# Row-phase pipeline of the key, value and query projections: how staged context tiles are named across trips

A Trainium2 kernel in Tile, reviewed for correctness before it was run.

## The reference

~~~python
import numpy as np
import jax
import jax.numpy as jnp
def _softmax(x, axis=-1):
    return jax.nn.softmax(x, axis=axis)
def _gelu(x):
    return jax.nn.gelu(x, approximate=True)
def _silu(x):
    return jax.nn.silu(x)
def _sigmoid(x):
    return jax.nn.sigmoid(x)
def _layernorm(x, axis=-1, eps=1e-05):
    m = jnp.mean(x, axis=axis, keepdims=True)
    v = jnp.var(x, axis=axis, keepdims=True)
    return (x - m) / jnp.sqrt(v + eps)
def _scatter_add(tgt, idx, src, axis=0):
    return tgt.at[idx].add(src)
def _segment_sum(src, seg, n):
    return jax.ops.segment_sum(src, seg, n)
kernel_name = 'mk_flamingo_gated_d1_seqx_r4_5f5b74'
def setup_inputs(seed: int=0):
    np.random.seed(seed)
    _w = jnp.asarray
    def _rec_inputs():
        import jax
        import jax.numpy as jnp
        _rk = jax.random.key(seed)
        x = 7.22e-05 + 1 * jax.random.normal(jax.random.fold_in(_rk, 1), (4, 512, 512), jnp.float32)
        _lenS = 512 - jax.random.randint(jax.random.fold_in(_rk, 7), (4,), 0, max(1, 512 // 4) + 1, jnp.int32)
        _lenS2 = 1024 - jax.random.randint(jax.random.fold_in(_rk, 8), (4,), 0, max(1, 1024 // 4) + 1, jnp.int32)
        _ctx_2048P = jax.random.normal(jax.random.fold_in(_rk, 11), (4, 16, 512), jnp.float32)
        _ctx_2048c = jax.random.dirichlet(jax.random.fold_in(_rk, 511), 0.3 * jnp.ones((16,), jnp.float32), (4, 1024))
        _ctx_2048t = jnp.einsum('bsk,bkd->bsd', _ctx_2048c, _ctx_2048P)
        _ctx_2048t = _ctx_2048t * jax.lax.rsqrt(jnp.mean(jnp.square(_ctx_2048t)) + 1e-12) * 0.953939
        ctx_2048 = -0.000514642 + 1.00011 * (_ctx_2048t + 0.3 * jax.random.normal(jax.random.fold_in(_rk, 611), (4, 1024, 512), jnp.float32))
        _g = jax.random.normal(jax.random.fold_in(_rk, 9001), (2, 1), jnp.float32)
        _g = jnp.sign(_g) * jnp.maximum(jnp.abs(_g), 1.0) + (_g == 0) * 1.0
        g_xattn = _g[0]
        g_ffn = _g[1]
        return (x, ctx_2048, g_xattn, g_ffn)
    x, ctx_2048, g_xattn, g_ffn = _rec_inputs()
    def _L0_xattn_setup():
        import jax, jax.numpy as jnp
        import numpy as np
        D_MODEL = 512
        NUM_HEADS = 16
        HEAD_DIM = D_MODEL // NUM_HEADS
        def _fq_sym(x, axis):
            s = jnp.max(jnp.abs(x), axis=axis, keepdims=True) / 127.0
            s = jnp.maximum(s, 1e-08)
            q = jnp.clip(jnp.round(x / s), -127.0, 127.0) * s
            return x + jax.lax.stop_gradient(q - x)
        def _fq_unsigned(x, axis):
            s = jnp.max(x, axis=axis, keepdims=True) / 255.0
            s = jnp.maximum(s, 1e-08)
            q = jnp.clip(jnp.round(x / s), 0.0, 255.0) * s
            return x + jax.lax.stop_gradient(q - x)
        key = jax.random.key(seed)
        ks = jax.random.split(key, 8)
        B, N, M, C = (2, 512, 128, D_MODEL)
        return {'x': jax.random.normal(ks[0], (B, N, C), jnp.float32), 'cond': jax.random.normal(ks[1], (B, M, C), jnp.float32), 'Wq': jax.random.normal(ks[2], (C, C), jnp.float32) * 0.02, 'bq': jnp.zeros((C,), jnp.float32), 'Wkv': jax.random.normal(ks[3], (C, 2 * C), jnp.float32) * 0.02, 'bkv': jnp.zeros((2 * C,), jnp.float32), 'Wp': jax.random.normal(ks[4], (C, C), jnp.float32) * 0.02, 'bp': jnp.zeros((C,), jnp.float32)}
    _L0_xattn_all = _L0_xattn_setup()
    _L0_xattn_in = {k: v for k, v in _L0_xattn_all.items() if k in ('Wq', 'bq', 'Wkv', 'bkv', 'Wp', 'bp')}
    del _L0_xattn_all
    def _L0_ffn_setup():
        import jax, jax.numpy as jnp
        import numpy as np
        EPS = 1e-05
        def rms_norm(x):
            return x * jax.lax.rsqrt(jnp.mean(x * x, axis=-1, keepdims=True) + EPS)
        def act_quant(x):
            scale = 127.0 / jnp.clip(jnp.max(jnp.abs(x), axis=-1, keepdims=True), 1e-05)
            q = jnp.clip(jnp.round(x * scale), -128.0, 127.0) / scale
            return x + jax.lax.stop_gradient(q - x)
        def weight_quant(w):
            scale = 1.0 / jnp.clip(jnp.mean(jnp.abs(w)), 1e-05)
            q = jnp.clip(jnp.round(w * scale), -1.0, 1.0) / scale
            return w + jax.lax.stop_gradient(q - w)
        def bitlinear158(x, w, b):
            xq = act_quant(rms_norm(x))
            wq = weight_quant(w)
            return jnp.einsum('bsd,od->bso', xq, wq) + b
        def layer_norm(x, g, b):
            mu = jnp.mean(x, axis=-1, keepdims=True)
            var = jnp.mean((x - mu) ** 2, axis=-1, keepdims=True)
            return (x - mu) * jax.lax.rsqrt(var + EPS) * g + b
        key = jax.random.key(seed)
        ks = jax.random.split(key, 3)
        d, inner = (512, 2048)
        x = jax.random.normal(ks[0], (4, 512, d), dtype=jnp.float32)
        w1 = jax.random.normal(ks[1], (inner, d), dtype=jnp.float32) * 0.02
        b1 = jnp.zeros((inner,), jnp.float32)
        ln_g = jnp.ones((inner,), jnp.float32)
        ln_b = jnp.zeros((inner,), jnp.float32)
        w2 = jax.random.normal(ks[2], (d, inner), dtype=jnp.float32) * 0.02
        b2 = jnp.zeros((d,), jnp.float32)
        return {'x': x, 'w1': w1, 'b1': b1, 'ln_g': ln_g, 'ln_b': ln_b, 'w2': w2, 'b2': b2}
    _L0_ffn_all = _L0_ffn_setup()
    _L0_ffn_in = {k: v for k, v in _L0_ffn_all.items() if k in ('w1', 'b1', 'ln_g', 'ln_b', 'w2', 'b2')}
    del _L0_ffn_all
    return {'x': x, 'ctx_2048': ctx_2048, 'g_xattn': g_xattn, 'g_ffn': g_ffn, 'L0_xattn_Wq': _L0_xattn_in['Wq'], 'L0_xattn_bq': _L0_xattn_in['bq'], 'L0_xattn_Wkv': _L0_xattn_in['Wkv'], 'L0_xattn_bkv': _L0_xattn_in['bkv'], 'L0_xattn_Wp': _L0_xattn_in['Wp'], 'L0_xattn_bp': _L0_xattn_in['bp'], 'L0_ffn_w1': _L0_ffn_in['w1'], 'L0_ffn_b1': _L0_ffn_in['b1'], 'L0_ffn_ln_g': _L0_ffn_in['ln_g'], 'L0_ffn_ln_b': _L0_ffn_in['ln_b'], 'L0_ffn_w2': _L0_ffn_in['w2'], 'L0_ffn_b2': _L0_ffn_in['b2']}
def reference(x, ctx_2048, g_xattn, g_ffn, L0_xattn_Wq, L0_xattn_bq, L0_xattn_Wkv, L0_xattn_bkv, L0_xattn_Wp, L0_xattn_bp, L0_ffn_w1, L0_ffn_b1, L0_ffn_ln_g, L0_ffn_ln_b, L0_ffn_w2, L0_ffn_b2):
    import jax
    import jax.numpy as jnp
    def _L0_xattn_ref(x, cond, Wq, bq, Wkv, bkv, Wp, bp):
        import jax, jax.numpy as jnp
        import numpy as np
        D_MODEL = 512
        NUM_HEADS = 16
        HEAD_DIM = D_MODEL // NUM_HEADS
        def _fq_sym(x, axis):
            s = jnp.max(jnp.abs(x), axis=axis, keepdims=True) / 127.0
            s = jnp.maximum(s, 1e-08)
            q = jnp.clip(jnp.round(x / s), -127.0, 127.0) * s
            return x + jax.lax.stop_gradient(q - x)
        def _fq_unsigned(x, axis):
            s = jnp.max(x, axis=axis, keepdims=True) / 255.0
            s = jnp.maximum(s, 1e-08)
            q = jnp.clip(jnp.round(x / s), 0.0, 255.0) * s
            return x + jax.lax.stop_gradient(q - x)
        B, N, C = x.shape
        H, hd = (NUM_HEADS, HEAD_DIM)
        q = (x @ Wq + bq).reshape(1, B * N, H, hd)
        kv = (cond @ Wkv + bkv).reshape(1, -1, 2, H, hd)
        k, v = (kv[:, :, 0], kv[:, :, 1])
        scale = 1.0 / np.sqrt(hd).astype(np.float32)
        q = jnp.transpose(q * scale, (0, 2, 1, 3))
        k = jnp.transpose(k, (0, 2, 1, 3))
        v = jnp.transpose(v, (0, 2, 1, 3))
        q = _fq_sym(q, axis=-1)
        k = _fq_sym(k, axis=-1)
        v = _fq_sym(v, axis=2)
        attn = jnp.einsum('bhqd,bhkd->bhqk', q, k)
        attn = jax.nn.softmax(attn.astype(jnp.float32), axis=-1)
        attn = _fq_unsigned(attn, axis=-1)
        out = jnp.einsum('bhqk,bhkd->bhqd', attn, v)
        out = jnp.transpose(out, (0, 2, 1, 3)).reshape(B, N, C)
        return out @ Wp + bp
    def _L0_ffn_ref(x, w1, b1, ln_g, ln_b, w2, b2):
        import jax, jax.numpy as jnp
        import numpy as np
        EPS = 1e-05
        def rms_norm(x):
            return x * jax.lax.rsqrt(jnp.mean(x * x, axis=-1, keepdims=True) + EPS)
        def act_quant(x):
            scale = 127.0 / jnp.clip(jnp.max(jnp.abs(x), axis=-1, keepdims=True), 1e-05)
            q = jnp.clip(jnp.round(x * scale), -128.0, 127.0) / scale
            return x + jax.lax.stop_gradient(q - x)
        def weight_quant(w):
            scale = 1.0 / jnp.clip(jnp.mean(jnp.abs(w)), 1e-05)
            q = jnp.clip(jnp.round(w * scale), -1.0, 1.0) / scale
            return w + jax.lax.stop_gradient(q - w)
        def bitlinear158(x, w, b):
            xq = act_quant(rms_norm(x))
            wq = weight_quant(w)
            return jnp.einsum('bsd,od->bso', xq, wq) + b
        def layer_norm(x, g, b):
            mu = jnp.mean(x, axis=-1, keepdims=True)
            var = jnp.mean((x - mu) ** 2, axis=-1, keepdims=True)
            return (x - mu) * jax.lax.rsqrt(var + EPS) * g + b
        h = jax.nn.silu(bitlinear158(x, w1, b1))
        h = jax.nn.gelu(h, approximate=False)
        h = layer_norm(h, ln_g, ln_b)
        return bitlinear158(h, w2, b2)
    x = x + jnp.tanh(g_xattn[0]) * _L0_xattn_ref(_layernorm(x, axis=-1), ctx_2048, L0_xattn_Wq, L0_xattn_bq, L0_xattn_Wkv, L0_xattn_bkv, L0_xattn_Wp, L0_xattn_bp)
    x = x + jnp.tanh(g_ffn[0]) * _L0_ffn_ref(_layernorm(x, axis=-1), L0_ffn_w1, L0_ffn_b1, L0_ffn_ln_g, L0_ffn_ln_b, L0_ffn_w2, L0_ffn_b2)
    return x
_drawn_inputs = setup_inputs
def setup_inputs(seed=0):
    import zlib
    import numpy as np
    out = dict(_drawn_inputs(seed))
    spreads = {'L0_xattn_bq': (0.0, 2.0),
     'L0_xattn_bkv': (0.0, 0.1),
     'L0_xattn_bp': (0.0, 0.1),
     'L0_ffn_b1': (0.0, 0.1),
     'L0_ffn_ln_g': (1.0, 0.2),
     'L0_ffn_ln_b': (0.0, 0.1),
     'L0_ffn_b2': (0.0, 0.1)}
    factors = {'L0_xattn_Wq': 4.249}
    for name, (base, spread) in spreads.items():
        noise = np.random.default_rng([zlib.crc32(name.encode()), seed]).standard_normal(out[name].shape)
        drawn = base * np.exp(spread * noise) if base else spread * noise
        out[name] = jnp.asarray(drawn.astype(out[name].dtype))
    for name, factor in factors.items():
        out[name] = (out[name] * factor).astype(out[name].dtype)
    return out
~~~

## The kernel before

This version read memory that it had not written, or went out of bounds:

~~~text
RuntimeError: Attempt to read data for sbuf tensor cT_246 (id: 57) accessed memory that's partially uninitialized
~~~

Parts that the change does not touch are left out, as marked.

~~~python
import math
from collections import defaultdict
from contextlib import ExitStack
from functools import partial
import concourse.bass as bass
import concourse.tile as tile
from concourse import mybir
from concourse._compat import with_exitstack
from concourse.masks import make_identity
F32 = mybir.dt.float32
BF16 = mybir.dt.bfloat16
F16 = mybir.dt.float16
I16 = mybir.dt.int16
U8 = mybir.dt.uint8
I32 = mybir.dt.int32
AF = mybir.ActivationFunctionType
ALU = mybir.AluOpType
AX = mybir.AxisListType
PSUM = bass.MemoryType.PSUM
DRAM = bass.MemoryType.DRAM
P = 128
EPS = 1e-5
MAGIC = 12582912.0
LN255 = math.log(255.0)
INT_STEP = 2.0**-24
# ... lines 26 to 46 left out
):
# ... lines 48 to 51 left out
    NQ, C = x.shape
    NK = cond.shape[0]
    H, HD = 16, 32
    INNER = w1.shape[0]
    QT, KT, CC, IC = NQ // P, NK // P, C // P, INNER // P
    HPG = P // HD
    NG = H // HPG
    QSCALE = 1.0 / math.sqrt(HD)
    def row(v, width):
        return v.rearrange("(a w) -> a w", a=1).broadcast_to([P, width])
    keep = ctx.enter_context(tc.tile_pool(name="keep", bufs=1))
    dram = ctx.enter_context(tc.tile_pool(name="dram", bufs=1, space=DRAM))
    ident = keep.tile([P, P], F32, name="ident")
    make_identity(nc, ident)
    ident_b = keep.tile([P, P], BF16, name="ident_b")
    nc.vector.tensor_copy(ident_b, ident)
    ones = keep.tile([P, P], F32, name="ones")
    nc.vector.memset(ones, 1.0)
    eps = keep.tile([P, 1], F32, name="eps")
    nc.vector.memset(eps, EPS)
    c128 = keep.tile([P, 1], F32, name="c128")
    nc.vector.memset(c128, 128.0)
    ln255 = keep.tile([P, 1], F32, name="ln255")
    nc.vector.memset(ln255, LN255)
    tg1 = keep.tile([P, 1], F32, name="tg1")
    nc.sync.dma_start(tg1, row(g_xattn, 1))
    tg2 = keep.tile([P, 1], F32, name="tg2")
# ... lines 79 to 81 left out
    sq = keep.tile([P, QT, H], F32, name="sq")
    nsq = keep.tile([P, QT, H], F32, name="nsq")
    sv = keep.tile([P, NG], F32, name="sv")
    isv = keep.tile([P, NG], F32, name="isv")
    bv = keep.tile([P, NG], F32, name="bv")
    rowsum = keep.tile([P, QT, H], F32, name="rowsum")
    KB = 512
    q4d = dram.tile([NQ, HPG * C], BF16, name="q4d")
    k4d = dram.tile([NK // HPG, HPG * C], BF16, name="k4d")
    skd = dram.tile([H, NK], F32, name="skd")
    VB = 4
    cTd = [dram.tile([P, CC, VB * P], F32, name=f"cTd{n}") for n in range(KT // VB)]
    vtd = [dram.tile([P, NK], F32, name=f"vtd{g}") for g in range(NG)]
    TG = 4
    ods = [dram.tile([C, TG * P], F32, name=f"od{n}") for n in range(QT // TG)]
    w1q = dram.tile([INNER, C], BF16, name="w1q")
    w2q = dram.tile([C, INNER], F16, name="w2q")
    ws = keep.tile([P, 2], F32, name="ws")
    iws = keep.tile([P, 2], F32, name="iws")
    def rstd_of(pool, var, scale=1.0):
        r = pool.tile([P, 1], F32, tag="rstd", name="rstd")
        nc.scalar.activation(r, var, AF.Sqrt, bias=eps, scale=scale)
        nc.vector.reciprocal(r, r)
        return r
    def stats_of(pool, t, n):
        st = pool.tile([P, n // 512, nc.vector.BN_STATS_DIM], F32, tag=f"st{n}", name="st")
        for i in range(n // 512):
            nc.vector.bn_stats(st[:, i, :], t[:, i * 512 : (i + 1) * 512])
        mv = pool.tile([P, nc.vector.BN_AGGR_DIM], F32, tag="mv", name="mv")
        nc.vector.bn_aggr(mv, st)
        return mv
    def round_to(dst, src):
        nc.vector.tensor_scalar(dst, src, MAGIC, MAGIC, ALU.add, ALU.subtract)
    NR = 9
    wp_sb = keep.tile([P, CC, C], F32, name="wp_sb")
    vecs = {}
    for name in ("bp", "b2"):
        vecs[name] = keep.tile([P, C], F32, name=f"{name}_sb")
    b1r = keep.tile([NR, INNER], BF16, name="b1r")
    def load_for_ffn(pool):
        nc.sync.dma_start(wp_sb, wp.rearrange("(c p) n -> p c n", p=P))
        for name, v, tg in (("bp", bp, tg1), ("b2", b2, tg2)):
            nc.sync.dma_start(vecs[name], row(v, C))
        bf = pool.tile([1, INNER], F32, tag="wt", name="bf")
        nc.sync.dma_start(bf, b1.rearrange("(a w) -> a w", a=1))
        return bf
    def vectors_for_ffn(bf, pool):
        for name, tg in (("bp", tg1), ("b2", tg2)):
            nc.gpsimd.tensor_scalar(vecs[name], vecs[name], tg, 0.0, ALU.mult, ALU.add)
        for n in range(3):
            part = pool.tile([1, INNER], BF16, tag="wi", name="part")
            nc.gpsimd.tensor_copy(part, bf)
            if n < 2:
                nc.gpsimd.tensor_tensor(bf, bf, part, ALU.subtract)
            for a in range(3):
                nc.gpsimd.dma_start(b1r[3 * a + n : 3 * a + n + 1, :], part)
    def key_tile(n):
        a, b = divmod(n, HPG)
        return (a // HPG * HPG + b) * HPG + a % HPG
    at_tile = {key_tile(n): n for n in range(KT)}
    right = partial(tc.tile_pool, side="right")
    flex = ctx.enter_context(right(name="flex", bufs=1))
    vqp = ctx.enter_context(right(name="vq", bufs=2))
    ah = ctx.enter_context(right(name="ah", bufs=2))
    fs = ctx.enter_context(tc.tile_pool(name="fs", bufs=2))
    def view(t, at, shape, dtype):
        n = math.prod(shape) * mybir.dt.size(dtype)
        v = t[:, at : at + n].bitcast(dtype)
        return v.rearrange("p (a b) -> p a b", a=shape[0]) if len(shape) == 2 else v
    KIB = 1024
    fx = flex.tile([P, 21 * KIB], U8, name="fx")
    class Ring:
        def __init__(self, *views):
            self.views, self.n = views, 0
        def next(self):
            self.n += 1
            return self.views[(self.n - 1) % len(self.views)]
    def ring(t, at, shape, dtype, n):
        size = math.prod(shape) * mybir.dt.size(dtype)
        return Ring(*(view(t, at + k * size, shape, dtype) for k in range(n)))
    vqs = {}
    heads = {}
    PIECES = 8
    def load_piece(h, n):
        if h not in heads:
            heads[h] = (
                ah.tile([P, 1, NK // HPG], BF16, name="kT"),
                ah.tile([P, NK], F32, name="skb"),
                ah.tile([P, 1, NQ], BF16, name="qT"),
            )
        kT, skb, qT = heads[h]
        if n in (2, 3):
            a = (n - 2) * NK // 2
            nc.sync.dma_start(
                skb[:, a : a + NK // 2],
                skd[h : h + 1, a : a + NK // 2].broadcast_to([P, NK // 2]),
            )
            return
        dst, src, n = (kT, k4d, n) if n < 2 else (qT, q4d, n - 4)
        a = n * KB
        nc.sync.dma_start_transpose(
            dst[:, :, a : a + KB], src[a : a + KB, h * P : (h + 1) * P]
        )
    def value_scale(g, vmx):
        nc.vector.tensor_reduce(
            sv[:, g : g + 1], vmx, AX.X, ALU.max, apply_absolute_value=True
        )
        nc.vector.tensor_scalar(
            sv[:, g : g + 1], sv[:, g : g + 1], 1.0 / 127.0, 1e-8, ALU.mult, ALU.max
        )
        nc.vector.reciprocal(isv[:, g : g + 1], sv[:, g : g + 1])
    def value_integers(vi, g, vt):
        nc.scalar.activation(vi, vt, AF.Identity, scale=isv[:, g : g + 1])
        return vi
    def values_by_key(vh, g, j, vi):
        nc.gpsimd.tensor_copy(vh, vi)
        if g not in vqs:
            vqs[g] = vqp.tile([P, KT, P], F16, name="vq")
        nc.sync.dma_start_transpose(vqs[g][:, j * VB : (j + 1) * VB, :], vh)
    def projection_step(g):
        nc.gpsimd.tensor_scalar(
            wp_sb[:, g, :], wp_sb[:, g, :], sv[:, g : g + 1], 1.0 / INT_STEP, ALU.mult, ALU.mult
        )
    def integers(pool, f, scale):
        f3 = f.rearrange("p (h d) -> p h d", d=HD)
        amax = pool.tile([P, H], F32, tag="amax", name="amax")
        nc.vector.tensor_reduce(amax, f3, AX.X, ALU.max, apply_absolute_value=True)
        nc.vector.tensor_scalar(scale, amax, 1.0 / 127.0, 1e-8, ALU.mult, ALU.max)
        inv = pool.tile([P, H], F32, tag="inv", name="inv")
        nc.vector.reciprocal(inv, scale)
        nc.vector.tensor_tensor(f3, f3, inv.unsqueeze(2).to_broadcast([P, H, HD]), ALU.mult)
    def transposed(t, psum, tT):
        pt = psum.tile([P, CC, P], F32, tag="tr", name="tr")
        for c in range(CC):
            nc.tensor.transpose(pt[:, c, :], t[:, c * P : (c + 1) * P], ident)
        nc.scalar.copy(tT, pt)
        return tT
    def values_weight(g):
        return wkv[:, C + g * P : C + (g + 1) * P].rearrange("(c p) n -> p c n", p=P)
    def heads3(ap):
        return ap.rearrange("p (h d) -> p h d", d=HD)
    with tc.tile_pool(name="pw", bufs=1) as pw, tc.tile_pool(
        name="pp", bufs=2
    ) as pp, tc.tile_pool(name="pl", bufs=3) as pl, tc.tile_pool(
        name="wr", bufs=2
    ) as wr, tc.tile_pool(name="ps", bufs=2, space=PSUM) as ps:
        WP = C // P
        wabs = pw.tile([P, 2, 2 * WP], F32, name="wabs")
        pieces = []
        def weight_piece(n, i, mats):
            v = mats[n].rearrange("(a p) c -> p a c", p=P)
            k = v.shape[1] // WP
            return v[:, i * k : (i + 1) * k, :], k
        def piece_load(j):
            n, i = divmod(j, WP)
            src, k = weight_piece(n, i, (w1, w2))
            wt = wr.tile([P, INNER], F32, name="wt")
            nc.sync.dma_start(wt.rearrange("p (a c) -> p a c", a=k), src)
            pieces.append(wt)
        def piece_sum(j):
            n, i = divmod(j, WP)
            wt = pieces.pop(0)
            for half in range(2):
                w_h = wt[:, half * INNER // 2 : (half + 1) * INNER // 2]
                at = 2 * i + half
                nc.scalar.activation(w_h, w_h, AF.Abs, accum_out=wabs[:, n, at : at + 1])
        def weight_scales():
            part = pw.tile([P, 2], F32, name="part")
            nc.vector.tensor_reduce(part, wabs, AX.X, ALU.add)
            tot = ps.tile([P, 2], F32, tag="mm", name="tot")
            nc.tensor.matmul(tot, ones, part, start=True, stop=True)
            nc.vector.tensor_scalar(ws, tot, 1.0 / (C * INNER), 1e-5, ALU.mult, ALU.max)
            nc.vector.reciprocal(iws, ws)
        def piece_ternary(j):
            n, i = divmod(j, WP)
            wt = pieces.pop(0)
            nc.scalar.activation(wt.bitcast(I32), wt, AF.Identity, scale=iws[:, n : n + 1])
            wi = wr.tile([P, INNER], (BF16, F16)[n], tag="wi", name="wi")
            nc.gpsimd.tensor_scalar(wi, wt.bitcast(I32), 1.0, -1.0, ALU.min, ALU.max)
            pieces.append(wi)
        def piece_store(j):
            n, i = divmod(j, WP)
            dst, k = weight_piece(n, i, (w1q, w2q))
            nc.sync.dma_start(dst, pieces.pop(0).rearrange("p (a c) -> p a c", a=k))
        wk_sb = [pw.tile([P, C], F32, name=f"wk{c}_sb") for c in range(CC)]
        wv_sb = pw.tile([P, CC, P], F32, name="wv_sb")
        wq_sb = pw.tile([P, CC, C], F32, name="wq_sb")
        bk_sb = pw.tile([P, C], F32, name="bk_sb")
        bq_sb = pw.tile([P, C], F32, name="bq_sb")
        skall = pw.tile([P, H, KT], F32, name="skall")
        vt = view(fx, 0, (KT // VB, VB * P), F32)
        vmx = pw.tile([P, KT // VB], F32, name="vmx")
        LEAD, END = 8, 4
        order = [("k", t) for t in range(LEAD)]
        for t in range(QT - END):
            a = LEAD + 2 * t
            order += [("q", t), ("k", a), ("k", a + 1)]
        order += [("q", t) for t in range(QT - END, QT)]
        assert len(order) == KT + QT
        rows_in, turned = {}, {}
        rows4 = {}
        def load_rows(i):
            kind, t = order[i]
            rows_in[i] = pl.tile([P, C], F32, tag="in", name="in")
            src, n = (cond, key_tile(t)) if kind == "k" else (x, t)
            nc.sync.dma_start(rows_in[i], src[n * P : (n + 1) * P, :])
        def normalise(i):
            xt = rows_in[i]
            mv = stats_of(pp, xt, C)
            r = rstd_of(pp, mv[:, 1:2])
            nc.vector.tensor_scalar(xt, xt, mv[:, 0:1], r, ALU.subtract, ALU.mult)
        def turn_rows(i):
            kind, t = order[i]
            if kind == "q":
                tT = pp.tile([P, CC, P], F32, tag="tT", name="xT")
            else:
                if t % VB == 0:
                    rows4["cT"] = pp.tile([P, CC, VB * P], F32, name="cT")
                tT = rows4["cT"][:, :, t % VB * P : (t % VB + 1) * P]
            turned[i] = transposed(rows_in.pop(i), ps, tT)
        def project_rows(i):
            kind, t = order[i]
            tT = turned.pop(i)
            acc = ps.tile([P, C], F32, tag="mm", name=f"{kind}acc")
            for c in range(CC):
                nc.tensor.matmul(
                    acc,
                    tT[:, c, :],
                    wk_sb[c] if kind == "k" else wq_sb[:, c, :],
                    start=(c == 0),
                    stop=(c == CC - 1),
                )
            if kind == "k" and t % VB == VB - 1:
                vacc = ps.tile([P, VB * P], F32, tag="v", name="vacc")
                for c in range(CC):
                    nc.tensor.matmul(
                        vacc, wv_sb[:, c, :], rows4["cT"][:, c, :],
                        start=(c == 0), stop=(c == CC - 1),
                    )
                nc.scalar.activation(vt[:, t // VB, :], vacc, AF.Identity, bias=bv[:, 0:1])
            return acc
        def quantise_rows(i, acc):
            kind, t = order[i]
            f = pp.tile([P, C], F32, tag="f", name="f")
            if kind == "k":
                nc.vector.tensor_tensor(f, acc, bk_sb, ALU.add)
                integers(pp, f, skall[:, :, key_tile(t)])
                if t % HPG == 0:
                    rows4["k"] = pp.tile([P, H, HPG, HD], BF16, name="rows4k")
                round_to(rows4["k"][:, :, t % HPG, :], heads3(f))
                if t % VB == VB - 1:
                    nc.vector.tensor_reduce(
                        vmx[:, t // VB : t // VB + 1], vt[:, t // VB, :], AX.X, ALU.max,
                        apply_absolute_value=True,
                    )
            else:
                nc.vector.scalar_tensor_tensor(f, acc, QSCALE, bq_sb, ALU.mult, ALU.add)
                integers(pp, f, sq[:, t, :])
                r4 = rows4["q", t] = pp.tile([P, H, HPG, HD], BF16, name="rows4q")
                round_to(r4[:, :, 0, :], heads3(f))
                nc.gpsimd.tensor_scalar(nsq[:, t, :], sq[:, t, :], -1.0, 0.0, ALU.mult, ALU.add)
        def spread_rows(i):
            kind, t = order[i]
            if kind == "q":
                r4 = rows4["q", t]
                nc.scalar.copy(
                    r4[:, :, 1:, :], r4[:, :, 0:1, :].to_broadcast([P, H, HPG - 1, HD])
                )
        def store_rows(i):
            kind, t = order[i]
            if kind == "q":
                nc.sync.dma_start(
                    q4d[t * P : (t + 1) * P, :],
                    rows4.pop(("q", t)).rearrange("p h r d -> p (h r d)"),
                )
            elif t % HPG == HPG - 1:
                j = t // HPG
                nc.sync.dma_start(
                    k4d[j * P : (j + 1) * P, :],
                    rows4["k"].rearrange("p h r d -> p (h r d)"),
                )
        def store_turned(i):
            kind, t = order[i]
            if kind == "k" and t % VB == VB - 1:
                nc.sync.dma_start(cTd[t // VB], rows4["cT"])
        def key_scales():
            pt = ps.tile([P, CC, P], F32, tag="tr", name="skp")
            for c in range(CC):
                a = c * HPG
                nc.tensor.transpose(
                    pt[:, c, :], skall[:, a : a + HPG, :].rearrange("p h t -> p (h t)"), ident
                )
            skT = pp.tile([P, CC, P], F32, tag="tT", name="skT")
            nc.scalar.copy(skT, pt)
            nc.sync.dma_start(skd.rearrange("(c a) (t n) -> (a t) c n", c=CC, n=P), skT)
            value_scale(0, vmx)
        extra = defaultdict(list)
        extra[0] += [partial(nc.sync.dma_start, wv_sb, values_weight(0))]
        extra[1] += [
            partial(nc.sync.dma_start, bv, bkv[C:].rearrange("(g p) -> p g", p=P)),
        ]
        extra[3] += [
            partial(nc.sync.dma_start, wq_sb, wq.rearrange("(c p) n -> p c n", p=P)),
            partial(nc.sync.dma_start, bq_sb, row(bq, C)),
        ]
        extra[4] += [partial(nc.vector.tensor_scalar, bq_sb, bq_sb, QSCALE, None, ALU.mult)]
        for j in range(8):
            extra[6 + 2 * j].append(partial(piece_load, j))
            extra[8 + 2 * j].append(partial(piece_sum, j))
            extra[24 + 2 * j + j // 2].append(partial(piece_load, j))
            extra[26 + 2 * j + j // 2].append(partial(piece_ternary, j))
            extra[28 + 2 * j + j // 2].insert(0, partial(piece_store, j))
        extra[23] += [weight_scales]
        def ffn_load():
            pieces.append(load_for_ffn(wr))
        extra[22].append(ffn_load)
        extra[23].append(lambda: vectors_for_ffn(pieces.pop(0), wr))
        LASTK = KT + QT - END - 1
        for n in range(4):
            extra[LASTK + 1 + n].append(partial(load_piece, 0, n))
        with tc.manual_schedule():
            load_rows(0)
            for c in range(CC):
                nc.scalar.dma_start(wk_sb[c], wkv[c * P : (c + 1) * P, :C])
            nc.sync.dma_start(bk_sb, row(bkv[:C], C))
            for i in range(1, 4):
                load_rows(i)
            turn_rows(0)
            n = len(order)
            for i in range(n + 2):
                if i + 4 < n:
                    load_rows(i + 4)
                if i + 1 < n:
                    turn_rows(i + 1)
                if 0 <= i - 1 < n:
                    spread_rows(i - 1)
                if i + 2 < n and order[i + 2][0] == "q":
                    normalise(i + 2)
                if i < n:
                    acc = project_rows(i)
                    store_turned(i)
                    quantise_rows(i, acc)
                if i == LASTK + 1:
                    key_scales()
                if 0 <= i - 2 < n:
                    store_rows(i - 2)
                for f in extra.pop(i, ()):
                    f()
            assert not extra
            for m in range(4):
                load_piece(0, 4 + m)
            projection_step(0)
    CHUNKS = ((0, 1536), (1536, 1536), (3072, 1024))
    late = partial(tc.tile_pool, reuse_waits="tile")
    asb = ctx.enter_context(late(name="as", bufs=2))
    ar = ctx.enter_context(late(name="ar", bufs=3))
    at = ctx.enter_context(late(name="at", bufs=2))
    asc = ctx.enter_context(late(name="asc", bufs=2, space=PSUM))
    aav = ctx.enter_context(late(name="aav", bufs=1, space=PSUM))
    wvs = ring(fx, 0, (CC, P), F32, 2)
    cTs = ring(fx, 4 * KIB, (CC, 256), F32, 2)
    vgs = ring(fx, 12 * KIB, (VB * P,), F32, 2)
    vis = ring(fx, 16 * KIB, (VB * P,), I16, 2)
    vhs = ring(fx, 18 * KIB, (VB * P,), F16, 2)
    PAIR = (H - 2) * QT
    steps = [(h, t) for h in range(H - 2) for t in range(QT)] + [
        (h, tg * TG + a) for tg in range(QT // TG) for h in (H - 2, H - 1) for a in range(TG)
    ]
    live = {}
    plan = defaultdict(list)
    first = {}
    def first_integer(j):
        first[j] = value_integers(vis.next(), 0, vt[:, j, :])
    def first_turn(j):
        values_by_key(vhs.next(), 0, j, first.pop(j))
    for j in range(KT // VB):
        plan[j // 2, 1 + j % 2].append(partial(first_integer, j))
        plan[1 + j // 2, j % 2].append(partial(first_turn, j))
    VW = 256
    NV = NK // VW
    def plan_group(g, i):
        wv_g = wvs.next()
        vmx = fs.tile([P, KT // VB], F32, name="vmx")
        state = {}
        def load(j):
            cT = cTs.next()
            b, a = divmod(j * VW, VB * P)
            nc.sync.dma_start(cT, cTd[b][:, :, a : a + VW])
            state["cT", j] = cT
        def product(j, c):
            if c == 0:
                state["acc"] = aav.tile([P, 512], F32, name="vacc")[:, :VW]
            nc.tensor.matmul(
                state["acc"], wv_g[:, c, :], state["cT", j][:, c, :],
                start=(c == 0), stop=(c == CC - 1),
            )
        def leave(j):
            b, a = divmod(j * VW, VB * P)
            if a == 0:
                state["v", b] = vgs.next()
            nc.scalar.activation(
                state["v", b][:, a : a + VW],
                state.pop("acc"),
                AF.Identity,
                bias=bv[:, g : g + 1],
            )
            state.pop(("cT", j))
        def store(b):
            v = state.pop(("v", b))
            nc.vector.tensor_reduce(
                vmx[:, b : b + 1], v, AX.X, ALU.max, apply_absolute_value=True
            )
            nc.sync.dma_start(vtd[g][:, b * VB * P : (b + 1) * VB * P], v)
        def fetch(j):
            vt = vgs.next()
            nc.sync.dma_start(vt, vtd[g][:, j * VB * P : (j + 1) * VB * P])
            state["vt", j] = vt
        def integer(j):
            state["vi", j] = value_integers(vis.next(), g, state.pop(("vt", j)))
        def turn(j):
            values_by_key(vhs.next(), g, j, state.pop(("vi", j)))
        nc.sync.dma_start(wv_g, values_weight(g))
        load(0)
        for j in range(NV):
            u = i + 1 + 3 * j
            for c in range(CC):
                plan[u + c // 2, c % 2 * 2].append(partial(product, j, c))
            if j + 1 < NV:
                plan[u, 1].append(partial(load, j + 1))
            plan[u + 1, 2].append(partial(leave, j))
            if (j + 1) * VW % (VB * P) == 0:
                plan[u + 2, 1].append(partial(store, j * VW // (VB * P)))
        u = i + 1 + 3 * NV
        plan[u + 2, 0].append(partial(value_scale, g, vmx))
        plan[u + 2, 2].append(partial(projection_step, g))
        for j in range(KT // VB):
            plan[u + 1 + j, 1].append(partial(fetch, j))
            plan[u + 3 + j, 0].append(partial(integer, j))
            plan[u + 4 + j, 0].append(partial(turn, j))
    def scores(i, n):
        h, t = steps[i]
        kT, skb, qT = heads[h]
        if n == 0:
            live[i] = (
                asb.tile([P, NK], F32, name="s"),
                ar.tile([P, len(CHUNKS)], F32, name="m3"),
            )
        s, m3 = live[i]
        k0, w = CHUNKS[n]
        ps_s = asc.tile([P, CHUNKS[0][1]], F32, name="ps_s")
        for b in range(k0 // KB, (k0 + w) // KB):
            a, r = divmod(b, HPG)
            rows = slice(r * HD, (r + 1) * HD)
            nc.tensor.matmul(
                ps_s[:, b * KB - k0 : (b + 1) * KB - k0],
                qT[rows, 0, t * P : (t + 1) * P],
                kT[rows, 0, a * KB : (a + 1) * KB],
                start=True,
                stop=True,
                tile_position=(r * HD, 0),
            )
        nc.vector.tensor_tensor_reduce(
            s[:, k0 : k0 + w],
            ps_s[:, :w],
            skb[:, k0 : k0 + w],
            1.0,
            m3[:, n - 1 : n] if n else -3.0e38,
            ALU.mult,
            ALU.max,
            m3[:, n : n + 1],
        )
    def exps(i):
        h, t = steps[i]
        s, m3 = live.pop(i)
        nb = ar.tile([P, 1], F32, name="nb")
        nc.scalar.activation(
            nb,
            m3[:, len(CHUNKS) - 1 :],
            AF.Identity,
            bias=ln255,
            scale=nsq[:, t, h : h + 1],
        )
        r = ar.tile([P, NK], U8, name="r")
        nc.scalar.activation(
            r.rearrange("p (n two) -> p two n", two=2),
# ... lines 567 to 572 left out
        if t % 2 == 0:
            heads["p", h, t // 2] = at.tile([P, 2, KT // 2, P], I16, name="pT", bufs=5)
# ... lines 575 to 580 left out
    def plan_values(i, h, tg):
        pTs = [heads.pop(("p", h, tg * TG // 2 + u)) for u in range(TG // 2)]
        acc = aav.tile([P, 512], F32, name="acc")[:, :P]
        vq = vqs[h // HPG]
        NW = KT // 2 // 4
        spreads = {}
        def spread(k, u, cast=nc.gpsimd.tensor_copy):
            if u == 0:
                spreads[k] = at.tile([P, TG, 2 * NW, P], F16, name="rT")
# ... lines 590 to 612 left out
        def leave():
            o = ar.tile([P, P], F32, name="o", bufs=2)
# ... lines 615 to 623 left out
    GT = 2
    NGT = QT // GT
    dq1 = keep.tile([P, QT], F32, name="dq1")
    w1T = view(fx, 0, (CC, INNER), BF16)
    xis = ring(fx, 16 * KIB, (GT, C + P), BF16, 2).views
    less = keep.tile([1, P], F16, name="less")
    ones_h = keep.tile([P, 1], F16, name="ones_h")
# ... lines 631 to 638 left out
    def take_head():
        return [
            bytes_of(ah.tile([P, *shape], dtype, name=name))
# ... lines 642 to 645 left out
    def take_values():
        v = bytes_of(vqp.tile([P, KT, P], F16, name="vq"))
# ... lines 648 to 650 left out
    def take_first_head():
# ... lines 652 to 654 left out
        fm["xn"] = view(b, 4 * KIB, (GT, C), F32)
        fm["xqT"] = ring(b, 8 * KIB, (CC + 1, GT * P), BF16, 2)
        fm["wsum"] = view(b, 13 * KIB, (C,), F16)[:1, :]
        fm["wide"] = view(b, 14 * KIB, (H, HD), F32)
        fm["o"] = Ring(*ring(c, 0, (NG, P), F32, 2).views, *fm["o"].views)
    def take_second_head():
# ... lines 661 to 665 left out
        ps_a, ps_b = (asc.tile([P, 1536], F32, name="ps_s") for _ in range(2))
        fm["ph"] = Ring(*(p[:, :1024].rearrange("p (n w) -> p n w", n=2) for p in (ps_a, ps_b)))
        fm["tr"], fm["py"] = ps_a[:, 1024:], ps_b[:, 1024:]
    def take_scores():
        ss = [bytes_of(asb.tile([P, NK], F32, name="s")) for _ in range(2)]
        fm["hs"] = [view(s, 8 * KIB * k, (INNER,), F32) for s in ss for k in range(2)]
        fm["h"] = Ring(*fm["hs"])
    def take_rest():
        pTs = [bytes_of_4(at.tile([P, 2, KT // 2, P], I16, name="pT", bufs=5)) for _ in range(5)]
        rTs = [bytes_of_4(at.tile([P, TG, KT // 4, P], F16, name="rT")) for _ in range(2)]
        rs = [ar.tile([P, NK], U8, name="r") for _ in range(3)]
        vq = bytes_of(vqp.tile([P, KT, P], F16, name="vq"))
# ... lines 678 to 689 left out
        fm["py2"] = Ring(*(aav.tile([P, 512], F32, name=name) for name in ("acc", "vacc")))
    def bytes_of_4(t):
        return t.rearrange("p a b c -> p (a b c)").bitcast(U8)
    def small(name, w=GT, bufs=2):
        return fs.tile([P, w], F32, name=name, bufs=bufs)
# ... lines 695 to 763 left out
    def steps_x(g):
        step = fs.tile([P, GT, H], F32, name="step")
# ... lines 766 to 798 left out
    def residual_x(t):
        py = ff.pop(("py", t))
        nc.vector.scalar_tensor_tensor(X[t], py, tg1, X[t], ALU.mult, ALU.add)
        st = fs.tile([P, nc.vector.BN_STATS_DIM], F32, name="st")
        nc.vector.bn_stats(st, X[t])
        if t % GT == 0:
            ff["mv", t // GT] = fs.tile([P, GT, nc.vector.BN_AGGR_DIM], F32, name="mv")
# ... lines 806 to 833 left out
    def turned_x(t):
        g, i = divmod(t, GT)
        pt = fm["tr"].bitcast(BF16)
        pt = pt[:, : (CC + 1) * P].rearrange("p (c n) -> p c n", c=CC + 1)
        for c in range(CC + 1):
            nc.tensor.transpose(pt[:, c, :], xis[g % 2][:, i, c * P : (c + 1) * P], ident_b)
        ff["ptx", t] = pt
# ... lines 841 to 845 left out
    def hidden(t, n2):
# ... lines 847 to 852 left out
        for n in range(2):
            at = (n2 * 2 + n) * 512
            for c in range(CC):
                nc.tensor.matmul(
                    ph[:, n, :], xqT[:, c, tok], w1T[:, c, at : at + 512],
                    start=(c == 0), stop=False,
                )
            nc.tensor.matmul(
                ph[:, n, :], xqT[:NR, CC, tok], b1r[:, at : at + 512], start=False, stop=True
            )
        nc.scalar.activation(
# ... lines 864 to 985 left out
    def first_steps(t):
        turned_steps(t, aav.tile([P, 512], F32, name="vacc"))
    def first_project(t, n):
        half, k = divmod(n, NG)
        if n == 0:
            ff["py", t] = aav.tile([P, 512], F32, name="vacc")
# ... lines 992 to 1139 left out
_INS = [
# ... lines 1141 to 1144 left out
_OUTS = [((4, 512, 512), "float32")]
def kernel(**inputs):
# ... lines 1147 to 1153 left out
    for name in _INS:
        a = _np.ascontiguousarray(inputs[name])
        arrays[f"in_{name}_dram"] = a
        args.append(nc.dram_tensor(f"in_{name}_dram", a.shape, _mybir.dt.from_np(a.dtype), kind="ExternalInput").ap())
    for i, (shape, dtype) in enumerate(_OUTS):
        dt = _mybir.dt.from_np(_np.dtype(dtype))
        args.append(nc.dram_tensor(f"out_{i}_dram", shape, dt, kind="ExternalOutput").ap())
# ... lines 1161 to 1166 left out
~~~

## The change

The first phase streams 32 key tiles and 16 query tiles through load, transpose, projection, quantisation and store, with stages running different numbers of trips ahead or behind. Four transposed key tiles share one `cT` buffer, which feeds the group-0 value projection and is then saved to DRAM for the later value groups. The change gives every four-tile block its own entry in `rows4`, keyed by `t // VB`. The transpose of the next block can then start while the projection and store of the current block still refer to their own tile.

~~~diff
--- before.py
+++ after.py
@@ -295,10 +295,10 @@
             if kind == "q":
                 tT = pp.tile([P, CC, P], F32, tag="tT", name="xT")
             else:
                 if t % VB == 0:
-                    rows4["cT"] = pp.tile([P, CC, VB * P], F32, name="cT")
-                tT = rows4["cT"][:, :, t % VB * P : (t % VB + 1) * P]
+                    rows4["cT", t // VB] = pp.tile([P, CC, VB * P], F32, name="cT")
+                tT = rows4["cT", t // VB][:, :, t % VB * P : (t % VB + 1) * P]
             turned[i] = transposed(rows_in.pop(i), ps, tT)
         def project_rows(i):
             kind, t = order[i]
             tT = turned.pop(i)
@@ -314,9 +314,9 @@
             if kind == "k" and t % VB == VB - 1:
                 vacc = ps.tile([P, VB * P], F32, tag="v", name="vacc")
                 for c in range(CC):
                     nc.tensor.matmul(
-                        vacc, wv_sb[:, c, :], rows4["cT"][:, c, :],
+                        vacc, wv_sb[:, c, :], rows4["cT", t // VB][:, c, :],
                         start=(c == 0), stop=(c == CC - 1),
                     )
                 nc.scalar.activation(vt[:, t // VB, :], vacc, AF.Identity, bias=bv[:, 0:1])
             return acc
@@ -362,9 +362,9 @@
                 )
         def store_turned(i):
             kind, t = order[i]
             if kind == "k" and t % VB == VB - 1:
-                nc.sync.dma_start(cTd[t // VB], rows4["cT"])
+                nc.sync.dma_start(cTd[t // VB], rows4["cT", t // VB])
         def key_scales():
             pt = ps.tile([P, CC, P], F32, tag="tr", name="skp")
             for c in range(CC):
                 a = c * HPG
~~~

## The check

The check is the build for the chip, then a run in the instruction-level simulator with its race detector on. The run must end, and the outputs must be finite and agree with the reference within bounds. The ways it can end:

A. it passes
B. a data race: two accesses to the same memory (SBUF, PSUM or DRAM) that nothing orders, a PSUM bank conflict among them
C. a semaphore race: a wait that different increments can meet, or an increment or clear that is not ordered with a wait and can change what the wait sees
D. deadlock or hang: instructions wait on each other for ever, whether the build finds the cycle, the simulator stops, or the run times out
E. NaN or inf turns up in an output or on the way
F. wrong values: finite, but they differ from the reference by more than the check allows
G. a read of memory that was never written or still holds another tile's data, or an access out of bounds
H. the build refuses the kernel: no space, an operand or instruction that the hardware rules do not allow, or a check of the builder such as low-precision accumulation
I. the chip stops the program with an error

## The review, before the run

Sizes: NQ = 2048 and NK = 4096, so QT = 16, KT = 32, CC = 4, HPG = 4, VB = 4. `order` starts with k0 to k7, then repeats q, k, k twelve times, and ends with q12 to q15. That makes 48 entries.

**The repaired buffer, `cT`.** Trip i calls `turn_rows(i + 1)` before `project_rows(i)`. At i = 3 the turn of k4 opens block 1 while k3 still needs block 0. With the key `("cT", t // VB)`, the value matmul and `store_turned(3)` now read block 0, and all four of its quarters were written by turns 0 to 3. Safe.

**Slots of `cT`.** `pp` has two buffers. Block 2 is first written by the turn of k8 (index 9, trip 8), long after block 0 is stored in trip 3. Block 3 is first written in trip 14, after block 1's store in trip 7. No cycle appears, and the SBUF footprint is unchanged at 2 × 8 KiB.

**Other slots.** `in` has three buffers, and `load_rows(3)` comes before `turn_rows(0)` in the code. The load is on the SP queue and the transpose on PE, so the wait resolves. For `rows4q`, q14's first write on DVE waits for q12's store on SP, which depends only on earlier ACT and DVE work. Neither is touched by the change, and the earlier version got as far as reading data.

**Query rows.** They are keyed `rows4["q", t]` and popped at the store. The first quarter comes from `round_to`, and the other three come from `spread_rows` one trip before the store. Safe.

**Key rows, `rows4["k"]`.** This entry has the shape of the fault just repaired, and it still uses one bare key. `quantise_rows` replaces it under `if t % HPG == 0: rows4["k"] = pp.tile(...)`. The read is in `store_rows`, called as `store_rows(i - 2)`, after that trip's `quantise_rows(i, acc)`.

- Trip 3: k3 completes the first tile A (quarters 0 to 3).
- Trip 4: `quantise_rows(4)` has t = 4, so `rows4["k"]` becomes tile B and quarter 0 is written. `store_rows(2)` stores nothing.
- Trip 5: `quantise_rows(5)` writes quarter 1 of B. Then `store_rows(3)` has t % HPG == 3 and copies `rows4["k"]` to `k4d[0:128]`.

That DMA reads all of B, including `[:, :, 2:4, :]`, which nothing has written. B is the second tile of a two-buffer tag, so its slot is fresh. Synchronisation cannot help: the DMA depends only on writes already traced, and k6's write to quarter 2 is ordered after the read. Tile A is never stored.

The fault repeats in steady state. k7 (index 7) is stored in trip 9, where `quantise_rows(9)` handles k8 and has just opened a new tile. k11 (index 13) is stored in trip 15, where k12 opens another. Only k31 (index 43, stored in trip 45) has no successor and reads the right tile.

The earlier version had this fault too. It stopped first at trip 3's value matmul on `cT`; with that repaired, the trip-5 store is next. If the DMA source were not checked, the simulator's NaN fill would reach `k4d`, then `kT` and the scores.

**Also checked.** `wv_sb` is requested in trip 0 and `bv` in trip 1, before the trip-3 value product. `vt` is 16 KiB of the 21 KiB `fx`. The `vmx` column is reduced after its `vt` block is written. The changed matmul keeps 512 fp32 columns, one PSUM bank, with start and stop on the first and last c. Numerics are unchanged.

Least trusted place: `rows4["k"]` between `quantise_rows` and the two-trip-late `store_rows`.

Chances: A 2%, B 1%, C 1%, D 2%, E 4%, F 2%, G 86%, H 1%, I 1%.

Forecast: G.

## The result

The version read memory that it had not written, or went out of bounds.

~~~text
RuntimeError: Attempt to read data for sbuf tensor rows4k_298 (id: 65) accessed memory that's partially uninitialized
~~~

## The repair

A later version passed the same check. Against the failing version:

~~~diff
--- before.py
+++ after.py
@@ -321,20 +321,20 @@
                 nc.scalar.activation(vt[:, t // VB, :], vacc, AF.Identity, bias=bv[:, 0:1])
             return acc
         def quantise_rows(i, acc):
             kind, t = order[i]
             f = pp.tile([P, C], F32, tag="f", name="f")
             if kind == "k":
                 nc.vector.tensor_tensor(f, acc, bk_sb, ALU.add)
                 integers(pp, f, skall[:, :, key_tile(t)])
                 if t % HPG == 0:
-                    rows4["k"] = pp.tile([P, H, HPG, HD], BF16, name="rows4k")
-                round_to(rows4["k"][:, :, t % HPG, :], heads3(f))
+                    rows4["k", t // HPG] = pp.tile([P, H, HPG, HD], BF16, name="rows4k")
+                round_to(rows4["k", t // HPG][:, :, t % HPG, :], heads3(f))
                 if t % VB == VB - 1:
                     nc.vector.tensor_reduce(
                         vmx[:, t // VB : t // VB + 1], vt[:, t // VB, :], AX.X, ALU.max,
                         apply_absolute_value=True,
                     )
             else:
                 nc.vector.scalar_tensor_tensor(f, acc, QSCALE, bq_sb, ALU.mult, ALU.add)
                 integers(pp, f, sq[:, t, :])
                 r4 = rows4["q", t] = pp.tile([P, H, HPG, HD], BF16, name="rows4q")
@@ -352,19 +352,19 @@
             if kind == "q":
                 nc.sync.dma_start(
                     q4d[t * P : (t + 1) * P, :],
                     rows4.pop(("q", t)).rearrange("p h r d -> p (h r d)"),
                 )
             elif t % HPG == HPG - 1:
                 j = t // HPG
                 nc.sync.dma_start(
                     k4d[j * P : (j + 1) * P, :],
-                    rows4["k"].rearrange("p h r d -> p (h r d)"),
+                    rows4["k", t // HPG].rearrange("p h r d -> p (h r d)"),
                 )
         def store_turned(i):
             kind, t = order[i]
             if kind == "k" and t % VB == VB - 1:
                 nc.sync.dma_start(cTd[t // VB], rows4["cT", t // VB])
         def key_scales():
             pt = ps.tile([P, CC, P], F32, tag="tr", name="skp")
             for c in range(CC):
                 a = c * HPG
@@ -391,20 +391,20 @@
             extra[24 + 2 * j + j // 2].append(partial(piece_load, j))
             extra[26 + 2 * j + j // 2].append(partial(piece_ternary, j))
             extra[28 + 2 * j + j // 2].insert(0, partial(piece_store, j))
         extra[23] += [weight_scales]
         def ffn_load():
             pieces.append(load_for_ffn(wr))
         extra[22].append(ffn_load)
         extra[23].append(lambda: vectors_for_ffn(pieces.pop(0), wr))
         LASTK = KT + QT - END - 1
-        for n in range(4):
-            extra[LASTK + 1 + n].append(partial(load_piece, 0, n))
+        for k, n in ((-2, 4), (-1, 5), (0, 6), (1, 0), (2, 2), (2, 1), (3, 3)):
+            extra[LASTK + k].append(partial(load_piece, 0, n))
         with tc.manual_schedule():
             load_rows(0)
             for c in range(CC):
                 nc.scalar.dma_start(wk_sb[c], wkv[c * P : (c + 1) * P, :C])
             nc.sync.dma_start(bk_sb, row(bkv[:C], C))
             for i in range(1, 4):
                 load_rows(i)
             turn_rows(0)
             n = len(order)
@@ -422,20 +422,19 @@
                     store_turned(i)
                     quantise_rows(i, acc)
                 if i == LASTK + 1:
                     key_scales()
                 if 0 <= i - 2 < n:
                     store_rows(i - 2)
                 for f in extra.pop(i, ()):
                     f()
             assert not extra
-            for m in range(4):
-                load_piece(0, 4 + m)
+            load_piece(0, 7)
             projection_step(0)
     CHUNKS = ((0, 1536), (1536, 1536), (3072, 1024))
     late = partial(tc.tile_pool, reuse_waits="tile")
     asb = ctx.enter_context(late(name="as", bufs=2))
     ar = ctx.enter_context(late(name="ar", bufs=3))
     at = ctx.enter_context(late(name="at", bufs=2))
     asc = ctx.enter_context(late(name="asc", bufs=2, space=PSUM))
     aav = ctx.enter_context(late(name="aav", bufs=1, space=PSUM))
     wvs = ring(fx, 0, (CC, P), F32, 2)
~~~

## Which parts matter

Each of these was run through the same check:

- only the part of the repair at lines 400 to 401 (from `for n in range(4):`) of the failing version: read memory that it had not written, or went out of bounds, as before
- only the part of the repair at lines 431 to 432 (from `for m in range(4):`) of the failing version: read memory that it had not written, or went out of bounds, as before
- the repair without its part at lines 400 to 401 (from `for n in range(4):`) of the failing version: read memory that it had not written, or went out of bounds ("RuntimeError: Attempt to read data for sbuf tensor qT_1560 (id: 341) accessed memory that's uninitialized")
- the repair without its part at lines 431 to 432 (from `for m in range(4):`) of the failing version: passed the check

## Why

**The fault.** Every block of four key tiles shared one dictionary entry, while the store that reads the entry runs two trips behind the code that replaces it. `quantise_rows` opens a new tile with `if t % HPG == 0: rows4["k"] = pp.tile(...)`. `store_rows(i - 2)` reads `rows4["k"]` later in the same trip, after `quantise_rows(i, acc)`.

**Count.** `order` begins with k0 to k7 at indices 0 to 7.

- Trip 3 puts k3 into the last quarter of the first tile, A.
- Trip 4 handles k4, so `rows4["k"]` becomes tile B and quarter 0 is written.
- Trip 5 writes quarter 1 of B. It then runs `store_rows(3)`, where t % HPG is 3, and the DMA to `k4d[0:128]` takes all of B.

Quarters 2 and 3 of B are written only by trips 6 and 7. Those writes come after the read in code order, so the DMA does not wait for them. Half of B is unwritten when it is read, which fits "partially uninitialized" on `rows4k_298`. The message gives no trip; trip 5 comes from this count, as the first read of any `rows4k` tile.

The pattern repeats. k7 (index 7) is stored in trip 9, just after k8 opened another tile. k11 (index 13) is stored in trip 15, just after k12 did. Only k31 (index 43, stored in trip 45) has no successor.

**Why it appeared now.** These lines are the same in the version before. That one stopped first on `cT`, whose value matmul runs in trip 3. The `cT` change cured that read and exposed the next one.

**What removes it.** The lines that use `rows4["k", t // HPG]` in the allocation, the `round_to` write and the store. The delayed store now names the block that its own t belongs to. This is a cure: each store reads the tile holding its four key tiles, and the repaired version passed a check that compares the outputs. Two slots suffice. A is stored in trip 5, and the third tile is first written in trip 9.

**What has nothing to do with it.** The rest of the repair moves five of the eight head-0 loads (pieces 2 to 6) earlier. Either of its two parts alone still failed as before. The repair without the part at lines 431 to 432 passed; there pieces 4 to 6 are simply loaded twice.

The repair without the part at lines 400 to 401 failed on `qT_1560`, but for a different reason. The old loop loads only pieces 0 to 3 and the new tail loads only piece 7, so pieces 4, 5 and 6 are never requested. That run shows that the shortened tail depends on the early loads, not that the early loads cure the `rows4k` read.

**Not settled.** The rekeying alone, with both old load loops kept, was not run. By the code it should pass:

- Piece 0 at trip 44 needs blocks up to k15, stored in trip 21.
- Piece 1 at trip 45 follows the last key store, of that same trip.
- Pieces 2 and 3 follow `key_scales` in trip 44.
- Pieces 4 to 7 come after the loop.

That is the smallest repair the evidence supports (not run).

## On a chip

Yes, by the code, though no chip run is shown. The trip-5 DMA would copy k4, k5 and whatever bytes the unwritten half of the slot held into `k4d[0:128]`, and tile A would never be stored. All but the last of the eight key blocks would likewise receive the next block's unfinished tile, so the attention scores would be wrong with nothing in this code to report it.

## The review in hindsight

The review forecast G and named the tile that the tool then reported. The deciding step was to take the shape of the `cT` fault and look for it elsewhere: "This entry has the shape of the fault just repaired, and it still uses one bare key." It then counted trips 3, 4 and 5 in the order in which the loop body calls `quantise_rows(i, acc)` and `store_rows(i - 2)`. That showed which tile the name held at the moment of the store and which quarters were still unwritten.

It also saw why the earlier run had not reported this: that run stopped at trip 3, two trips sooner. Its claim that the repaired `cT` path was safe agrees with the result, where the message moved from `cT` to `rows4k`. It did not go through the `load_piece` schedule for head 0, but no run shows a fault there in this version. No step of the review is contradicted by the runs.

## What to carry to other kernels

When a fault comes from one name shared by pipeline stages that run at different trip offsets, check every other name that is opened in one stage and read in a delayed one. Here `cT` was rekeyed per block and `rows4["k"]` was not, and the next run stopped on it. For each such name, write out the trip that replaces it, the trip that reads it, and the call order within that trip. When loads are moved between two places, change both places together: the run with the rekeying and the shortened tail, but without the early loads, left three of the four `qT` pieces unloaded.
